# A change to a kernel

A Trainium2 kernel in raw Bass. Each change is traced through the code before it is run; then its result is given, and at the end why.

## The inputs

The reference program's inputs, by name, type and shape:

~~~text
x: float32 [2, 64, 64, 256]
L0_conv_Wq: float32 [256, 256]
L0_conv_Wk: float32 [256, 256]
L0_conv_Wv1: float32 [256, 256]
L0_conv_Wv2: float32 [256, 256]
L0_conv_Wo: float32 [256, 256]
L0_conv_ln_agg_g: float32 [256]
L0_conv_ln_agg_b: float32 [256]
L0_conv_W1: float32 [256, 512]
L0_conv_b1: float32 [512]
L0_conv_W2: float32 [512, 256]
L0_conv_b2: float32 [256]
L0_conv_ln_out_g: float32 [256]
L0_conv_ln_out_b: float32 [256]
L1_conv_mh_in_w: float32 [1160, 256]
L1_conv_mh_conv_w: float32 [640, 1, 4]
L1_conv_mh_conv_b: float32 [640]
L1_conv_mh_dt_bias: float32 [8]
L1_conv_mh_A_log: float32 [8]
L1_conv_mh_D: float32 [8]
L1_conv_mh_norm_w: float32 [512]
L1_conv_mh_out_w: float32 [256, 512]
L1_conv_mv_in_w: float32 [1160, 256]
L1_conv_mv_conv_w: float32 [640, 1, 4]
L1_conv_mv_conv_b: float32 [640]
L1_conv_mv_dt_bias: float32 [8]
L1_conv_mv_A_log: float32 [8]
L1_conv_mv_D: float32 [8]
L1_conv_mv_norm_w: float32 [512]
L1_conv_mv_out_w: float32 [256, 512]
L1_conv_fc_w: float32 [256, 1024]
L1_conv_fc_b: float32 [256]
~~~

## The kernel

This version passes the check below. Parts that the changes do not touch are left out, as marked.

~~~python
from contextlib import ExitStack
import concourse.bass as bass
from concourse import mybir
F32 = mybir.dt.float32
F32R = mybir.dt.float32r
ALU = mybir.AluOpType
ACT = mybir.ActivationFunctionType
AX_X = mybir.AxisListType.X
P = 128
BANK = 512
B, N, E = 2, 64, 256
H = 8
DK = E // H
PAIRS = H // 2
TOK = B * N * N
KT = E // P
F = 2 * E
FT = F // P
STRIPS = 4
STRIP_D = DK // STRIPS
SPLIT = (("hi", "hi"), ("lo", "hi"), ("hi", "lo"))
EPS = 1e-5
SCALE = DK ** -0.5
# ... lines 24 to 32 left out
L = 64
CHUNK = 512
TT = CHUNK // P
SEQS = CHUNK // L
NCHUNK = TOK // CHUNK
A_LOG_MAX = 80.0
def need(eng, sem, value):
    if isinstance(value, int) and value <= 0:
        return
    eng.wait_ge(sem, value)
def need_apart(eng, passed, *waits):
    for sem, value in waits:
        need(eng, sem, value)
    eng.sem_inc(passed, 1)
class Tools:
    def __init__(self, nc, ctx, tag):
        self.nc, self.ctx, self.tag = nc, ctx, tag
    def sb(self, name, shape, dt=F32):
        return self.ctx.enter_context(self.nc.sbuf_tensor(f"{self.tag}_{name}", shape, dt))
    def banks(self, n=8):
        return [self.ctx.enter_context(self.nc.psum_tensor(f"{self.tag}_bank{i}", [P, BANK], F32)) for i in range(n)]
    def sem(self, name):
        return self.nc.alloc_semaphore(name=f"{self.tag}_{name}")
class Chain:
    def __init__(self, eng, sem, base=0):
        self.eng, self.sem, self.base, self.n = eng, sem, base, 0
# ... lines 59 to 63 left out
    def wait(self):
        self.eng.wait_ge(self.sem, self.value())
# ... lines 66 to 73 left out
def block_attention(nc, x, W, qk_dram, v_dram, out_dram):
    NB = 3
    WB = 8
# ... lines 77 to 92 stand in the diff
        sb, sem = t_.sb, t_.sem
        bank = t_.banks(NB)
        X_ = [ctx.enter_context(nc.psum_tensor(f"att_x{u}", [P, BANK], F32)) for u in range(2)]
# ... lines 96 to 102 stand in the diff
        with early:
            e_ = Tools(nc, early, "att")
            wqk = e_.sb("wqk", [P, 2, KT, E])
            wqk_ = {n: e_.sb(f"wqk_{n}", [P, 2, KT, E], F32R) for n in ("hi", "lo")}
            qk = [e_.sb(f"qk{u}", [P, 4, CHUNK]) for u in range(2)]
        att = [sb("att0", [P, B * N, N])]
# ... lines 109 to 115 stand in the diff
            xT = {n: [e_.sb(f"xT{u}_{n}", [P, KT, CHUNK], F32R) for u in range(2)] for n in ("hi", "lo")}
        att.append(sb("att1", [P, B * N, N]))
        av = [sb(f"av{u}", [P, 2, DK, N]) for u in range(2)]
        ev = [sb(f"ev{u}", [P, EB, BANK]) for u in range(2)]
# ... lines 120 to 126 stand in the diff
        summed = sem("summed")
        exped, inverted, normed = sem("exped"), sem("inverted"), sem("normed")
        turned, t_copied, t_by_dve = sem("turned"), sem("t_copied"), sem("t_by_dve")
        qk_w_loaded, v_w_loaded, w_split = sem("qk_w_loaded"), sem("v_w_loaded"), sem("w_split")
        x_loaded = [sem(f"x_loaded{u}") for u in range(NX)]
# ... lines 132 to 138 stand in the diff
        o_copied, o_stored = sem("o_copied"), [sem(f"o_stored{u}") for u in range(2)]
        v1_dram = v_dram.rearrange("(b i l) (v r h d) -> v r b h l i d", b=B, i=N, v=2, r=PAIRS, h=2)[0]
        v2_dram = v_dram.rearrange("(b l j) (v r h d) -> v r b h l j d", b=B, l=N, v=2, r=PAIRS, h=2)[1]
# ... lines 142 to 144 left out
        T_ = [[X_[0][:, :], X_[1][:, :]], part[1:3]]
        Q_ = [b[:, :] for b in bank] + part
        x_rows = x.rearrange("(g t p) c -> g p t c", t=TT, p=P)
        qk_out = qk_dram.rearrange("(m p) t -> p m t", p=P)
        v_out = v_dram.rearrange("(g t p) c -> g p t c", t=TT, p=P)
# ... lines 150 to 155 left out
        NC = PAIRS * B
# ... lines 157 to 162 left out
        INVERT_AT = {exp_step[k * JK + JK - 1] + 2: k for k in range(NK)}
# ... lines 164 to 169 stand in the diff
                if u < 2 * XN:
                    need(sp, transposed, 2 * (u - NX) + 2)
                    sp.dma_start(xin[u % NX][:, :, :], x_rows[u % XN]).then_inc(x_loaded[u % NX], 16)
            def load_q(n):
                need(sp, scored, n * NG)
                for b in range(B):
                    sp.dma_start(q[b * 64:(b + 1) * 64, :],
                                 qk_dram[n * 64:(n + 1) * 64, b * N * N:(b + 1) * N * N]).then_inc(q_loaded, 16)
# ... lines 178 to 189 stand in the diff
            def load_v1(c, half):
                for h2 in range(2):
                    sp.dma_start(v1[half][h2 * N:(h2 + 1) * N, :, :],
                                 v1_dram[c // 2, c % 2, h2][:, half * (N // 2):(half + 1) * (N // 2)])\
                        .then_inc(v1_loaded[half], 16)
            def store(c, e):
                pr, b = c // 2, c % 2
                sp.wait_ge(o_copied, c * N + (e + 1) * EB)
                rows = out_dram[pr * 2 * DK:(pr + 1) * 2 * DK, b * N * N + e * EB * N:b * N * N + (e + 1) * EB * N]
# ... lines 199 to 201 left out
            load_x(0)
            for m, name in enumerate(("Wq", "Wk")):
                sp.dma_start(wqk[:, m], W[name].rearrange("(k p) n -> p k n", p=P)).then_inc(qk_w_loaded, 16)
            load_x(1)
            for m, name in enumerate(("Wv1", "Wv2")):
# ... lines 207 to 213 stand in the diff
            load_k(0, 0)
            load_k(0, 1)
# ... lines 216 to 243 stand in the diff
                    sp.wait_ge(v2_in_sb, c + 1)
# ... lines 245 to 253 stand in the diff
                        load_v1(c + 1, 0 if e == 7 else 1)
                    if c % 2 == 0 and n + 1 < PAIRS and e == 9:
                        load_q(n + 1)
                        load_k(n + 1, 0)
                        load_k(n + 1, 1)
            for u in range(2):
                sp.wait_ge(o_stored[u], 16 * STRIP_D * (B * PAIRS * N // EB // 2))
        PIECES = [(lo, min(lo + BANK // N, DD)) for lo in range(0, DD, BANK // N)]
        NP = len(PIECES)
        def product(eng, t, v2, d0, d1):
            a = att[t // STEPS % 2][:, t % STEPS * 2:t % STEPS * 2 + 2, :]
            return eng.tensor_tensor(av[t % 2][:, :, d0:d1, :], a.unsqueeze(2).broadcast_to((P, 2, d1 - d0, N)),
                                     v2.unsqueeze(1).broadcast_to((P, 2, d1 - d0, N)), ALU.mult)
        def wait_for_att(eng, t):
            if t == 0:
                eng.wait_ge(t_by_dve, N // JB // 2)
                eng.wait_ge(v_done, XN * TT)
            if t % STEPS == 0:
# ... lines 272 to 279 stand in the diff
            def norm(n, k):
                pool.wait_ge(inverted, n * NK + k + 1)
                v = raw[:, k * JK:(k + 1) * JK, :, :]
                pool.tensor_tensor(v, v, rinv[:, k * JK:(k + 1) * JK, :].unsqueeze(3).broadcast_to((P, JK, 2, N)),
                                   ALU.mult).then_inc(normed, 1)
            for t in range(XN):
                for e in range(2):
                    pool.wait_ge(qk_by[e], 2 * t + 2)
                pool.dma_start(qk_out[:, :, t * CHUNK:(t + 1) * CHUNK], qk[t % 2][:, :, :]).then_inc(qk_stored[t % 2], 16)
            for v in range(XN):
                if v in SUM_BESIDE:
# ... lines 291 to 297 stand in the diff
                wait_for_att(pool, t)
# ... lines 299 to 301 left out
                product(pool, t, v2sb[c % 2][:, :, :], DD, DK).then_inc(av_by_pool, 1)
                if n < PAIRS and m in NORM_AT:
                    norm(n, NORM_AT[m])
        @block.vector
        def _(dve):
            def least_of(n, k):
                if k == 0:
                    dve.wait_ge(s_copied, (n + 1) * NG)
                dve.tensor_reduce(least[:, k * JK:(k + 1) * JK, :], raw[:, k * JK:(k + 1) * JK, :, :], AX_X, ALU.min)\
                    .then_inc(least_found, 1)
            def invert(n, k):
                js = slice(k * JK, (k + 1) * JK)
                dve.wait_ge(exped, n * NK + k + 1)
                if n == 0 or k >= SUMS_BY_ACT:
                    dve.tensor_reduce(rsum[:, js, :], raw[:, js, :, :], AX_X, ALU.add).then_inc(summed, 1)
                    dve.wait_ge(summed, k + 1 if n == 0 else NK + (n - 1) * (NK - SUMS_BY_ACT) + k - SUMS_BY_ACT + 1)
                dve.reciprocal(rinv[:, js, :], rsum[:, js, :]).then_inc(inverted, 1)
            def copy_att(n, g):
                dve.wait_ge(turned, n * (N // JB) + g + 1)
                dve.tensor_copy(att[n % 2][:, :, g * JB:(g + 1) * JB],
                                X_[g % 2][:, :].rearrange("p (j m) -> p m j", j=JB)).then_inc(t_by_dve, 1)
            def split_w(n):
                src, loaded, parts = ((wqk[:, :, :, :], qk_w_loaded, wqk_),
                                      (wv[:, :, :, :].rearrange("p k v n -> p k (v n)"), v_w_loaded, wv_))[n]
                hi, lo = (parts[h][:] for h in ("hi", "lo"))
                dve.wait_ge(loaded, 32)
                dve.tensor_copy(hi, src).then_inc(w_split, 1)
                dve.wait_ge(w_split, 2 * n + 1)
                dve.tensor_tensor(lo, src, hi, ALU.subtract).then_inc(w_split, 1)
            def xT_lo(u):
                if u < 2 * XN:
                    for k in range(KT):
                        dve.wait_ge(xT_hi_ready, 2 * u + k + 1)
                        dve.tensor_tensor(xT["lo"][u % 2][:, k, :], T_[u // XN][k], xT["hi"][u % 2][:, k, :],
                                          ALU.subtract).then_inc(xT_lo_ready, 1)
            def evict_qk(t, m):
                if m == 1:
                    need(dve, qk_stored[t % 2], t // 2 * 16)
                dve.wait_ge(qk_done, 4 * t + m + 1)
# ... lines 341 to 349 stand in the diff
                evict_qk(t, 1)
# ... lines 351 to 367 left out
            for t in range(PAIRS * STEPS):
# ... lines 369 to 372 left out
                if first or last:
                    for i, (lo, hi) in enumerate(PIECES):
                        if first:
                            dve.wait_ge(v2_in_ps, NP * c + i + 1)
                        ins = product(dve, t, v2d[:, lo:hi], lo, hi)
# ... lines 378 to 382 left out
                if n < PAIRS and m in LEAST_AT:
                    least_of(n, LEAST_AT[m])
                if n < PAIRS and m in INVERT_AT:
                    invert(n, INVERT_AT[m])
        @block.tensor
        def _(pe):
            pe.wait_ge(ident_set, 2)
            qv = q[:, :].rearrange("p (i l) -> p l i", l=N)
            def scores(n, g):
                c = g * LB // KL
# ... lines 393 to 410 stand in the diff
                    pe.wait_ge(normed, n * NK + g // 2 + 1)
                if g >= 2:
                    pe.wait_ge(*((t_copied, t_by_dve)[g % 2], g // 2) if n == 0 else (t_copied, att_copied(n - 1) + g - 1))
                for j in range(JB):
                    mm = pe.transpose(X_[g % 2][:, j * P:(j + 1) * P],
                                      raw[:, g * JB + j].rearrange("p h l -> p (h l)"), ident[:, :])
                mm.then_inc(turned, 1)
            def row(c, i):
# ... lines 419 to 421 left out
                need(pe, o_copied, r - NB + 1)
                for s in range(STRIPS):
# ... lines 424 to 427 left out
                    mm = pe.matmul(bank[r % NB][s * M:(s + 1) * M, :], w[i // WB % 2][:, i % WB, s, :],
                                   av[r // 2 % 2][:, i % 2, s * STRIP_D:(s + 1) * STRIP_D, :], start=True, stop=True)
                mm.then_inc(i_done, 1)
            def turn_x(u):
                if u < 2 * XN:
                    pe.wait_ge(x_loaded[u % NX], u // NX * 16 + 16)
# ... lines 434 to 438 left out
                    for k in range(KT):
                        for tile in range(TT):
                            mm = pe.transpose(T_[u // XN][k][:, tile * P:(tile + 1) * P],
                                              xin[u % NX][:, tile, k * P:(k + 1) * P], ident[:, :])
# ... lines 443 to 453 left out
            def project_v(v, tile):
# ... lines 455 to 461 left out
                if r >= 0:
                    pe.wait_ge(v_by[r % 2], r // 2 + 1)
# ... lines 464 to 484 left out
            for t in range(PAIRS * STEPS):
                n, m = t // STEPS + 1, t % STEPS
                if t == 0:
                    for e in range(2):
                        pe.wait_ge(v_by[e], 2 * XN)
                for i in (0, 1):
                    row(t // (N // 2), t % (N // 2) * 2 + i)
                if n < PAIRS:
                    for g in GROUPS[m]:
                        scores(n, g)
                if n < PAIRS and m in TURN_AT:
                    turn(n, TURN_AT[m])
        @block.scalar
        def _(act):
            act.wait_ge(w_zeroed, 2)
            def copy_scores(n, g):
# ... lines 501 to 508 stand in the diff
                    if j % JK == 0:
                        act.wait_ge(least_found, n * NK + j // JK + 1)
                    for h in range(2):
                        a = raw[:, j, h, :]
                        if n == 0 or j >= SUMS_BY_ACT * JK:
                            ins = act.activation(a, a, ACT.Exp, scale=-1.0, bias=least[:, j, h:h + 1])
                        else:
                            ins = act.activation(a, a, ACT.Exp, scale=-1.0, bias=least[:, j, h:h + 1],
                                                 accum_out=rsum[:, j, h:h + 1])
                    if j % JK == JK - 1:
                        ins.then_inc(exped, 1)
# ... lines 520 to 527 stand in the diff
                act.wait_ge(v2_loaded, c * 32 + 32)
                need(act, av_by_pool, (c - 1) * (N // 2))
                act.activation(v2sb[c % 2][:, :, :], v2raw[:, DD:], ACT.Copy).then_inc(v2_in_sb, 1)
            def turn_v2(c, i):
# ... lines 532 to 537 left out
                lo, hi = PIECES[i]
                act.activation(v2d[:, lo:hi], v2raw[:, lo:hi], ACT.Copy).then_inc(v2_in_ps, 1)
            def build(c, k):
                half = k // 4
                if k % 4 == 0:
                    act.wait_ge(v1_loaded[half], c * 32 + 32)
                need(act, i_done, (c * 8 + k - 1) * WB)
                for h2 in range(2):
                    r = slice(h2 * N, (h2 + 1) * N)
                    act.activation(w[k % 2][r, :, :, h2 * 16:h2 * 16 + STRIP_D],
                                   v1[half][r, (k % 4) * WB:(k % 4 + 1) * WB, :]
                                   .rearrange("p i (s d) -> p i s d", s=STRIPS), ACT.Copy).then_inc(w_built, 1)
            def evict(c, i):
# ... lines 551 to 554 left out
                act.activation(ev[e % 2][:, i % EB, :], bank[(c * N + i) % NB][:, :], ACT.Copy).then_inc(o_copied, 1)
# ... lines 556 to 559 left out
            def xT_hi(u):
                if u < 2 * XN:
# ... lines 562 to 565 left out
                    for k in range(KT):
                        act.wait_ge(transposed, 2 * u + k + 1)
                        act.activation(xT["hi"][u % 2][:, k, :], T_[u // XN][k], ACT.Copy).then_inc(xT_hi_ready, 1)
            def evict_qk(t, m):
                if m == 0:
                    need(act, qk_stored[t % 2], t // 2 * 16)
                act.wait_ge(qk_done, 4 * t + m + 1)
# ... lines 573 to 581 stand in the diff
                xT_hi(t + 1)
                evict_qk(t, 2)
# ... lines 584 to 603 left out
            for t in range(PAIRS * STEPS):
# ... lines 605 to 618 left out
                if n < PAIRS and m in TURN_AT:
                    copy_att(n, TURN_AT[m])
                if n < PAIRS:
                    exps(n, *EXPS[m])
class Carried:
    def __init__(self, nc, ctx):
# ... lines 625 to 628 left out
        self.raw = [t_.sb(f"raw{d}", [P, n, NH]) for d in range(2)]
# ... lines 630 to 634 left out
def block_mlp(nc, x, attn_dram, W, x1, mamba, carried):
    with ExitStack() as ctx:
        t_ = Tools(nc, ctx, "mlp")
        sb, sem = t_.sb, t_.sem
        bank = t_.banks()
        WO_, HID_, OUT_ = bank[0:2], bank[2:6], bank[6:8]
# ... lines 641 to 643 left out
        wo, w1, w2 = sb("wo", [P, KT, E]), sb("w1", [P, KT, F]), sb("w2", [P, FT, E])
        b1 = sb("b1", [P, FT])
        row = {n: sb(n, [P, E]) for n in ("g1", "be1", "b2", "g2", "be2")}
        eps = sb("eps", [P, 1])
        att = [sb(f"att{u}", [P, KT, CHUNK]) for u in range(2)]
# ... lines 649 to 655 stand in the diff
        mv = [sb(f"mv{n}", [P, TT, 2]) for n in range(2)]
        std = [sb(f"std{n}", [P, TT]) for n in range(2)]
        rstd = [sb(f"rstd{n}", [P, TT]) for n in range(2)]
        wdt = sb("wdt", [P, KT, 32])
        x1T, raw_rows = sb("x1T", [P, KT, CHUNK]), sb("raw_rows", [P, P])
        win = sb("win", [P, KT, DT0])
        raw, dt, step_, dtb, nega = carried.raw, carried.dt, carried.step, carried.dtb, carried.nega
        ident_set, w_loaded, eps_set = sem("ident_set"), sem("w_loaded"), sem("eps_set")
        wo_loaded, rows_loaded = sem("wo_loaded"), sem("rows_loaded")
        in_loaded = [sem(f"in_loaded{u}") for u in range(2)]
# ... lines 666 to 672 stand in the diff
        o_stored = [sem(f"o_stored{u}") for u in range(2)]
# ... lines 674 to 687 left out
        def _(sp):
            def load(c, u):
                if c >= NCHUNK:
                    return
                need(sp, added, 2 * c - 2)
                sp.dma_start(att[u][:, :, :], attv[:, :, c * CHUNK:(c + 1) * CHUNK]).then_inc(in_loaded[u], 16)
# ... lines 694 to 708 left out
            sp.dma_start(w1[:, :, :], W["W1"].rearrange("(k p) n -> p k n", p=P)).then_inc(w_loaded, 16)
            sp.dma_start(w2[:, :, :], W["W2"].rearrange("(k p) n -> p k n", p=P)).then_inc(w_loaded, 16)
# ... lines 711 to 716 left out
            for c in range(NCHUNK):
# ... lines 718 to 723 left out
            for u in range(2):
                sp.wait_ge(o_stored[u], NCHUNK // 2 * 16)
        @block.gpsimd
        def _(pool):
# ... lines 728 to 733 stand in the diff
                    pool.tensor_copy(carried.win_hi[d][:, k], win[:, k]).then_inc(win_split, 1)
                pool.wait_ge(win_split, 2 * KT * d + KT)
                for k in range(KT):
                    pool.tensor_tensor(carried.win_lo[d][:, k], win[:, k], carried.win_hi[d][:, k], ALU.subtract)\
# ... lines 738 to 740 left out
        def _(pe):
            pe.wait_ge(ident_set, 2)
# ... lines 743 to 749 stand in the diff
                                       wo[:, k, :], start=(k == 0), stop=(k == KT - 1))
                    if t % 2:
                        mm.then_inc(wo_done, 1)
            def turn_h(c, u):
                if c >= NCHUNK:
                    return
                pe.wait_ge(h_ready, c + 1)
                for k in range(KT):
                    for t in range(TT):
                        mm = pe.transpose(WO_[k][:, t * P:(t + 1) * P], h[u][:, t, k * P:(k + 1) * P], ident[:, :])
                    mm.then_inc(h_turned, 1)
            def turn_x1(c):
# ... lines 762 to 764 left out
                pe.wait_ge(hid_ready, FT * min(c + 2, NCHUNK))
                need(pe, rows_copied, c)
                need(pe, raw_copied, 2 * c)
                for k in range(KT):
                    for t in range(TT):
                        mm = pe.transpose(HID_[k][:, t * P:(t + 1) * P], o[c % 2][:, t, k * P:(k + 1) * P], ident[:, :])
                    mm.then_inc(x1_turned, 1)
            def rows_of_dt(c):
# ... lines 773 to 777 left out
                for k in range(KT):
                    for t in range(TT):
                        mm = pe.matmul(HID_[0][t * 32:(t + 1) * 32, 0:P], wdt[:, k, :], x1T[:, k, t * P:(t + 1) * P],
                                       start=(k == 0), stop=(k == KT - 1))
                mm.then_inc(rows_done, 1)
            def turn_rows(c):
                if c < 0:
                    return
# ... lines 786 to 801 stand in the diff
                    if i == 1:
                        turn_rows(c - 2)
                need(pe, w2_added, 2 * c)
                for t in range(TT):
                    for i, k in enumerate(ORDER):
# ... lines 807 to 813 left out
                        turn_h(c + 1, 1 - u)
# ... lines 815 to 820 stand in the diff
                turn_x1(c - 2)
                mlp(c, c % 2)
            for c in (NCHUNK - 2, NCHUNK - 1):
# ... lines 824 to 827 left out
        def _(act):
# ... lines 829 to 832 left out
                act.activation(std[n][:, :], mv[n][:, :, 1], ACT.Sqrt, bias=eps[:, :]).then_inc(rooted[n], 1)
# ... lines 834 to 840 stand in the diff
                need(act, rows_done, c)
                for k in range(KT):
                    act.wait_ge(x1_turned, 2 * c + k + 1)
                    act.activation(x1T[:, k, :], HID_[k][:, :], ACT.Copy).then_inc(x1T_copied, 1)
            def copy_rows(c):
# ... lines 846 to 849 left out
                act.activation(raw_rows[:, :], HID_[0][:, 0:P], ACT.Copy).then_inc(rows_copied, 1)
            def copy_raw(c):
# ... lines 852 to 854 left out
                for d in range(2):
                    act.activation(raw[d][:, c * TT:(c + 1) * TT, :],
                                   HID_[1][:, 0:P].rearrange("p (t h) -> p t h", t=TT)[:, :, d * NH:(d + 1) * NH],
                                   ACT.Copy).then_inc(raw_copied, 1)
            def relu(c, u):
                need(act, w2_done, 2 * c)
                for i, m in enumerate(ORDER):
                    act.wait_ge(hid_done, FT * c + i + 1)
                    act.activation(hid[:, m, :], HID_[m][:, :], ACT.Relu, bias=b1[:, m:m + 1]).then_inc(hid_ready, 1)
                    if i == 0:
                        copy_rows(c - 2)
                    if i == 1:
                        copy_raw(c - 2)
                        if c + 1 < NCHUNK:
# ... lines 869 to 871 left out
            for c in range(NCHUNK):
# ... lines 873 to 881 left out
                if c == 11:
                    act.wait_ge(x_ready, 1)
                    act.activation(step_["e"][:, 0:HN, :], step_["e"][:, 0:HN, :], ACT.Exp, scale=-1.0).then_inc(e_ready, 1)
# ... lines 885 to 897 left out
        def _(dve):
# ... lines 899 to 901 left out
            def layer_norm(n, c, chain, v, out, gain, bias, done):
# ... lines 903 to 912 left out
                for t in range(TT):
                    ins = dve.tensor_scalar(out[:, t, :], v[:, t, :], mv[n][:, t, 0:1], rstd[n][:, t:t + 1],
                                            ALU.subtract, ALU.mult)
# ... lines 916 to 918 left out
            def front(c, u):
                chain = Chain(dve, f_chain, c * LINKS[0])
                dve.wait_ge(in_loaded[u], (c // 2) * 32 + 32)
                need(dve, h_turned, 2 * c - 2)
                for half in range(2):
                    dve.wait_ge(wo_done, 2 * c + half + 1)
                    s = slice(2 * half, 2 * half + 2)
                    dve.tensor_tensor(h[u][:, s, :], WO_[half][:, :].rearrange("p (t e) -> p t e", t=2),
                                      xin[u][:, s, :], ALU.add).then_inc(added, 1)
# ... lines 928 to 933 stand in the diff
                dve.wait_ge(b2_added, c + 1)
                for half in range(2):
                    dve.wait_ge(w2_done, 2 * c + half + 1)
# ... lines 937 to 942 stand in the diff
                layer_norm(1, c, chain, hb[u], o[u], row["g2"], row["be2"], o_ready)
            def softplus(c):
# ... lines 945 to 953 left out
                if c == 10:
                    dve.wait_ge(raw_copied, NCHUNK)
                    dve.tensor_tensor(s["x"], raw[0][:, 0:HN, :], per_head(dtb[0], HN), ALU.add).then_inc(dt_chain, 1)
# ... lines 957 to 959 left out
                if c == 12:
# ... lines 961 to 963 left out
                    dve.scalar_tensor_tensor(out=s["d"], in0=s["u"], scalar=-1.0, in1=s["e"],
                                             op0=ALU.add, op1=ALU.subtract).then_inc(u_ready, 1)
                if c == 14:
# ... lines 967 to 970 left out
                    dve.tensor_tensor(s["lnu"], s["lnu"], s["d"], ALU.subtract).then_inc(dt_chain, 1)
# ... lines 972 to 974 left out
                    dve.wait_ge(dt_chain, 5)
# ... lines 976 to 981 stand in the diff
                back(c, c % 2)
                softplus(c)
def block_mamba(nc, W2, x1, out, prev, carried, dt_dram):
    with ExitStack() as ctx:
        t_ = Tools(nc, ctx, "mb")
        sb, sem = t_.sb, t_.sem
        bank = t_.banks()
        PR_ = bank[0:3]
        G_ = bank[3]
        YA_, YB_ = bank[4:6], bank[6:8]
# ... lines 992 to 995 left out
        ALL = 2 * NCHUNK
# ... lines 997 to 1002 left out
        raw, dtt, step_of_dt, dtb, nega = carried.raw, carried.dt, carried.step, carried.dtb, carried.nega
# ... lines 1004 to 1010 left out
        xT_hi, xT_lo = sb("xT_hi", [P, KT, CHUNK], F32R), sb("xT_lo", [P, KT, CHUNK], F32R)
        cv = sb("cv", [P, GR, CHUNK])
# ... lines 1013 to 1018 left out
        S = sb("S", [P, PAIR, NH * L])
# ... lines 1020 to 1026 left out
        const_set, w_loaded, out_w_loaded = sem("const_set"), sem("w_loaded"), sem("out_w_loaded")
# ... lines 1028 to 1049 left out
        PARTS = [(0, HN, NT, -1), (1, 0, NT, 6)]
# ... lines 1051 to 1069 left out
        def _(sp):
# ... lines 1071 to 1084 left out
            def load_prev(c):
                if NCHUNK <= c < ALL:
                    if c == NCHUNK:
                        for u in range(2):
                            sp.wait_ge(o_stored[u], NCHUNK // 2 * 16)
                    sp.wait_ge(out_read, TT * (c - 1))
                    move("p", c, pv[c % 2], False, pv_loaded[c % 2])
            def load_decay(c):
                if c < ALL:
                    need(sp, scanned, PAIR * c)
                    for q in range(2):
                        src = dt_dram[way(c)].rearrange("(g q n) -> g q n", g=4, q=2)[c % NCHUNK // 4, q]
# ... lines 1097 to 1105 left out
            for d, w in enumerate(W2):
                sp.dma_start(cw[d][:], w["conv_w"]).then_inc(w_loaded, 16)
                sp.dma_start(cb[d][:], w["conv_b"]).then_inc(w_loaded, 16)
            for d, w in enumerate(W2):
                for dst, src in ((out_w[d], w["out_w"].rearrange("(k p) n -> p k n", p=P)),
                                 (fcw[d], w["fc_wT"].rearrange("(k p) n -> p k n", p=P)),
                                 (dskip[d][:, :], w["D"]), (normw[d][:, :], w["norm_w"])):
                    sp.dma_start(dst, src).then_inc(out_w_loaded, 16)
# ... lines 1114 to 1120 left out
            sp.dma_start(dt_dram[2].rearrange("(n p) h -> p n h", p=P), raw[1][:, :, :]).then_inc(raw_stored, 16)
# ... lines 1122 to 1145 left out
        def _(pool):
# ... lines 1147 to 1158 left out
            def inject(c):
                if c in (NCHUNK // 2, NCHUNK):
                    pool.wait_ge(dt_ready, c // (NCHUNK // 2))
# ... lines 1162 to 1178 left out
        def _(pe):
# ... lines 1180 to 1194 left out
            def turn_decay(n, b):
                _, n0, n1, _ = PARTS[n]
# ... lines 1197 to 1323 left out
        def _(act):
            def copy_x1(c):
                need(act, proj_done, NG * c)
                for k in range(KT):
                    act.wait_ge(turned, 2 * c + k + 1)
                    act.activation(xT_hi[:, k, :], PR_[(2, 0)[k]][:, :], ACT.Copy).then_inc(xT_copied, 1)
# ... lines 1330 to 1350 left out
            def copy_xtok(c):
                need(act, y_done, 4 * c)
                for p in range(PAIR):
                    act.wait_ge(xtok_done, PAIR * c + p + 1)
                    act.activation(xtok[:, p, :], PR_[XTOK_BANK[p]][:, :], ACT.Copy).then_inc(xtok_copied, 1)
            def square(c, half):
                act.wait_ge(gated, 2 * c + half + 1)
                s = slice(2 * half, 2 * half + 2)
                act.activation(zs[c % 2][:, s, :], y[:, s, :], ACT.Square).then_inc(squared, 1)
            def copy_sums(c):
                act.wait_ge(ss_done, c + 1)
                need(act, col_done, c)
                act.activation(ssr[:, :], PR_[1][:, :], ACT.Copy).then_inc(ss_copied, 1)
            def exp_negative(n):
                _, n0, n1, _ = PARTS[n]
# ... lines 1366 to 1368 left out
            def log_and_inverse(n):
                _, n0, n1, _ = PARTS[n]
# ... lines 1371 to 1375 left out
            def decay_of(n):
                _, n0, n1, _ = PARTS[n]
                act.wait_ge(prod_ready, n + 1)
                act.activation(step_of_dt["u"][:, n0:n1, :], step_of_dt["u"][:, n0:n1, :], ACT.Exp).then_inc(dA_ready, 1)
            def copy_dAT(n, b):
                _, n0, n1, _ = PARTS[n]
# ... lines 1382 to 1390 left out
            act.wait_ge(w_loaded, 16 * 4)
# ... lines 1392 to 1426 left out
        def _(dve):
# ... lines 1428 to 1439 left out
            def parts_of(n):
                d, n0, n1, _ = PARTS[n]
# ... lines 1442 to 1450 left out
            def one_plus(n):
# ... lines 1452 to 1455 left out
                dve.scalar_tensor_tensor(out=s["d"], in0=s["u"], scalar=-1.0, in1=s["e"],
                                         op0=ALU.add, op1=ALU.subtract).then_inc(u_ready, 1)
# ... lines 1458 to 1479 left out
            def tap(c, j, back):
# ... lines 1481 to 1486 left out
                src = PR_[j % 2][:, :].rearrange("p (s t) -> p s t", s=SEQS)[:, :, 0:L - back]
# ... lines 1488 to 1504 left out
            def add_skip(c, half):
# ... lines 1506 to 1508 left out
                for q in range(2):
                    dve.wait_ge(y_done, 4 * c + 2 * half + q + 1)
# ... lines 1511 to 1519 left out
            def gate(c, half):
                dve.wait_ge(y_read, 4 * c + 2 * half + 2)
                dve.wait_ge(z_silued, CT * c + 2 * half + 2)
# ... lines 1523 to 1527 left out
            def scale_out(c, t):
                if t == 0:
                    if way(c):
                        dve.wait_ge(pv_loaded[c % 2], 64 * ((c - NCHUNK) // 2 + 1))
# ... lines 1532 to 1598 left out
def build(nc, T, out):
    def scratch(name, shape):
        return nc.dram_tensor(name, shape, F32, kind="Internal").ap()
    qk = scratch("qk_t", (2 * E, TOK))
# ... lines 1603 to 1649 left out
~~~

## The check

Each version is built for the chip and then run in the instruction-level simulator with its race detector on. The run must end, and the outputs must be finite and agree with the reference within bounds. A version can fail by a data race, a semaphore race, a deadlock, NaN or inf, wrong values, a read of memory that it has not written, or a refusal by the build. The simulator fills memory that was never written with NaN and refuses most reads of bytes that still belong to an earlier tile.

## Change 1, to the kernel above

~~~diff
--- before.py
+++ after.py
@@ -77,16 +77,17 @@
     EB = 4
     DD = 22
     M = 32
+    L8 = 8
     LB = 4
     NG = N // LB
-    KL = 8
+    KL = 16
     JB = 4
     JK = 8
     NK = N // JK
     STEPS = N
     XN = TOK // CHUNK
     SUMS_BY_ACT = 5
-    NX = 4
+    NX, NV = 4, 3
     TERMS = [(k, xn, wn) for k in range(KT) for xn, wn in SPLIT]
     with ExitStack() as ctx:
         t_ = Tools(nc, ctx, "att")
@@ -96,7 +97,7 @@
         v2ps = ctx.enter_context(nc.psum_tensor("att_v2ps", [P, 3 * BANK], F32))
         ident = sb("ident", [P, P])
         q = sb("q", [P, N * N])
-        kb = [sb(f"kb{u}", [P, 2, KL, N]) for u in range(2)]
+        kb = [sb(f"kb{u}", [P, KL, N]) for u in range(2)]
         raw = sb("raw", [P, N, 2, N])
         least, rsum, rinv = sb("least", [P, N, 2]), sb("rsum", [P, N, 2]), sb("rinv", [P, N, 2])
         early = ExitStack()
@@ -109,7 +110,7 @@
         early = ExitStack()
         with early:
             e_ = Tools(nc, early, "att")
-            vs = [e_.sb(f"vs{u}", [P, TT, 2 * E]) for u in range(2)]
+            vs = [e_.sb(f"vs{u}", [P, TT, 2 * E]) for u in range(NV)]
             xin = [e_.sb(f"xin{u}", [P, TT, E]) for u in range(NX)]
             wv = e_.sb("wv", [P, KT, 2, E])
             wv_ = {n: e_.sb(f"wv_{n}", [P, KT, 2 * E], F32R) for n in ("hi", "lo")}
@@ -120,7 +121,7 @@
         v1, v2in = [sb(f"v1_{u}", [P, N // 2, DK]) for u in range(2)], sb("v2in", [P, N, DK])
         v2sb = [sb(f"v2sb{u}", [P, DK - DD, N]) for u in range(2)]
         w = [sb(f"w{u}", [P, WB, STRIPS, M]) for u in range(2)]
-        ident_set, kb_zeroed, q_loaded = sem("ident_set"), sem("kb_zeroed"), sem("q_loaded")
+        ident_set, q_loaded = sem("ident_set"), sem("q_loaded")
         k_loaded = [sem(f"k_loaded{u}") for u in range(2)]
         v1_loaded, v2_loaded = [sem(f"v1_loaded{u}") for u in range(2)], sem("v2_loaded")
         scored, s_copied, least_found = sem("scored"), sem("s_copied"), sem("least_found")
@@ -132,7 +133,8 @@
         transposed, xT_hi_ready, xT_lo_ready = sem("transposed"), sem("xT_hi_ready"), sem("xT_lo_ready")
         qk_done, v_done = sem("qk_done"), sem("v_done")
         qk_by, v_by = [[sem(f"{n}_by_{e}") for e in ("act", "dve")] for n in ("qk", "v")]
-        qk_stored, v_stored = [[sem(f"{n}_stored{u}") for u in range(2)] for n in ("qk", "v")]
+        qk_stored = [sem(f"qk_stored{u}") for u in range(2)]
+        v_stored = [sem(f"v_stored{u}") for u in range(NV)]
         v2_in_sb, v2_in_ps, v2_read = sem("v2_in_sb"), sem("v2_in_ps"), sem("v2_read")
         w_zeroed, w_built = sem("w_zeroed"), sem("w_built")
         av_by_dve, av_by_pool, i_done = sem("av_by_dve"), sem("av_by_pool"), sem("i_done")
@@ -164,6 +166,9 @@
         NORM_AT = {m + 1: k for m, k in INVERT_AT.items()}
         TURN_AT = {m + 1 + h: 2 * k + h for m, k in NORM_AT.items() for h in range(2)}
         block = ctx.enter_context(nc.Block())
+        def values_stored(eng, chunks):
+            for u in range(NV):
+                eng.wait_ge(v_stored[u], len(range(u, chunks, NV)) * 16)
         @block.sync
         def _(sp):
             def load_x(u):
@@ -178,12 +183,9 @@
             def load_k(n, c):
                 need(sp, scored, n * NG + (c - 1) * (KL // LB))
                 for b in range(B):
-                    for h2 in range(2):
-                        lo = (2 * b + h2) * DK
-                        src = qk_dram[E + n * 64 + h2 * DK:E + n * 64 + (h2 + 1) * DK,
-                                      b * N * N + c * KL * N:b * N * N + (c + 1) * KL * N]
-                        sp.dma_start(kb[c % 2][lo:lo + DK, h2, :, :], src.rearrange("p (l j) -> p l j", l=KL))\
-                            .then_inc(k_loaded[c % 2], 16)
+                    src = qk_dram[E + n * 64:E + (n + 1) * 64, b * N * N + c * KL * N:b * N * N + (c + 1) * KL * N]
+                    sp.dma_start(kb[c % 2][b * 64:(b + 1) * 64, :, :], src.rearrange("p (l j) -> p l j", l=KL))\
+                        .then_inc(k_loaded[c % 2], 16)
             def load_v2(c):
                 for h2 in range(2):
                     sp.dma_start(v2in[h2 * N:(h2 + 1) * N, :, :], v2_dram[c // 2, c % 2, h2]).then_inc(v2_loaded, 16)
@@ -207,7 +209,6 @@
                 sp.dma_start(wv[:, :, m], W[name].rearrange("(k p) n -> p k n", p=P)).then_inc(v_w_loaded, 16)
             for u in range(2, XN + 4):
                 load_x(u)
-            sp.wait_ge(kb_zeroed, 2)
             for u in range(2):
                 sp.wait_ge(qk_stored[u], XN // 2 * 16)
             load_q(0)
@@ -216,28 +217,22 @@
             for v in (4, 5, 6):
                 load_x(XN + v)
             load_k(0, 2)
-            load_x(XN + 7)
+            for v in (7, 8):
+                load_x(XN + v)
             load_k(0, 3)
-            load_k(0, 4)
-            load_x(XN + 8)
-            load_k(0, 5)
-            load_k(0, 6)
-            load_x(XN + 9)
-            load_k(0, 7)
-            load_x(XN + 10)
+            for v in (9, 10):
+                load_x(XN + v)
             load_q(1)
             load_k(1, 0)
             load_k(1, 1)
             for v in range(11, 15):
                 load_x(XN + v)
-            for u in range(2):
-                sp.wait_ge(v_stored[u], XN // 4 * 16)
+            values_stored(sp, XN // 2)
             load_v2(0)
             for half in range(2):
                 load_v1(0, half)
             load_x(XN + 15)
-            for u in range(2):
-                sp.wait_ge(v_stored[u], XN // 2 * 16)
+            values_stored(sp, XN)
             for c in range(NC):
                 n = c // 2 + 1
                 if c + 1 < NC:
@@ -245,9 +240,8 @@
                     sp.wait_ge(v2_in_ps, 3 * c + 3)
                     load_v2(c + 1)
                 for e in range(N // EB):
-                    if c % 2 == 0 and n < PAIRS:
-                        for k in {0: (2, 3), 1: (4, 5), 2: (6,), 3: (7,)}.get(e, ()):
-                            load_k(n, k)
+                    if c % 2 == 0 and n < PAIRS and e in (1, 2):
+                        load_k(n, e + 1)
                     store(c, e)
                     if c + 1 < NC and e in (7, 14):
                         sp.wait_ge(w_built, (c * 8 + (4 if e == 7 else 8)) * 2)
@@ -272,8 +266,6 @@
                 eng.wait_ge(t_copied, att_copied(t // STEPS))
         @block.gpsimd
         def _(pool):
-            for u in range(2):
-                pool.memset(kb[u][:, :, :, :], 0.0).then_inc(kb_zeroed, 1)
             make_identity(pool, ident, ident_set)
             for u in range(2):
                 pool.memset(w[u][:, :, :, :], 0.0).then_inc(w_zeroed, 1)
@@ -291,7 +283,7 @@
                     norm(0, SUM_BESIDE[v])
                 for e in range(2):
                     pool.wait_ge(v_by[e], 2 * v + 2)
-                pool.dma_start(v_out[v], vs[v % 2][:, :, :]).then_inc(v_stored[v % 2], 16)
+                pool.dma_start(v_out[v], vs[v % NV][:, :, :]).then_inc(v_stored[v % NV], 16)
             for t in range(PAIRS * STEPS):
                 n, m = t // STEPS + 1, t % STEPS
                 c = t // (N // 2)
@@ -341,9 +333,9 @@
                 dve.tensor_copy(qk[t % 2][:, m, :], Q_[(4 * t + m) % 6]).then_inc(qk_by[1], 1)
             def evict_v(v, tile):
                 if tile == 1:
-                    need(dve, v_stored[v % 2], v // 2 * 16)
+                    need(dve, v_stored[v % NV], v // NV * 16)
                 dve.wait_ge(v_done, TT * v + tile + 1)
-                dve.tensor_copy(vs[v % 2][:, tile, :], bank[(TT * v + tile) % NB][:, :]).then_inc(v_by[1], 1)
+                dve.tensor_copy(vs[v % NV][:, tile, :], bank[(TT * v + tile) % NB][:, :]).then_inc(v_by[1], 1)
             split_w(0)
             xT_lo(0)
             for t in range(XN):
@@ -393,18 +385,19 @@
                 if g == 0:
                     pe.wait_ge(q_loaded, n * 32 + 32)
                 if g * LB % KL == 0:
-                    pe.wait_ge(k_loaded[c % 2], (n * (N // KL // 2) + c // 2) * 64 + 64)
+                    pe.wait_ge(k_loaded[c % 2], (n * (N // KL // 2) + c // 2) * 32 + 32)
                 if g < 2 and n == 0:
                     pe.wait_ge(xT_lo_ready, 2 * XN)
                 elif g < 2:
                     pe.wait_ge(t_copied, att_copied(n - 1) + g - 1)
                 else:
                     pe.wait_ge(s_copied, n * NG + g - 1)
-                for l4 in range(LB):
+                for i in range(L8):
+                    l = g // 2 * L8 + i
                     for b in range(B):
-                        r = slice(b * 64, (b + 1) * 64)
-                        mm = pe.matmul(X_[g % 2][r, l4 * P:(l4 + 1) * P], qv[r, g * LB + l4, :],
-                                       kb[c % 2][r, :, (g * LB + l4) % KL, :], start=True, stop=True)
+                        r = slice((2 * b + g % 2) * DK, (2 * b + g % 2 + 1) * DK)
+                        mm = pe.matmul(X_[g % 2][b * 64:(b + 1) * 64, i * N:(i + 1) * N], qv[r, l, :],
+                                       kb[c % 2][r, l % KL, :], start=True, stop=True)
                 mm.then_inc(scored, 1)
             def turn(n, g):
                 if g % 2 == 0:
@@ -501,8 +494,8 @@
                 if g == 0:
                     need(act, turned, n * (N // JB))
                 act.wait_ge(scored, n * NG + g + 1)
-                act.activation(raw[:, :, :, g * LB:(g + 1) * LB],
-                               X_[g % 2][:, :].rearrange("p (l h j) -> p j h l", l=LB, h=2), ACT.Copy, scale=-SCALE)\
+                act.activation(raw[:, :, g % 2, g // 2 * L8:(g // 2 + 1) * L8],
+                               X_[g % 2][:, :].rearrange("p (l j) -> p j l", l=L8), ACT.Copy, scale=-SCALE)\
                     .then_inc(s_copied, 1)
             def exps(n, j0, j1):
                 for j in range(j0, j1):
@@ -520,8 +513,7 @@
             def copy_att(n, g):
                 act.wait_ge(turned, n * (N // JB) + g + 1)
                 if n == 1 and g == 0:
-                    for u in range(2):
-                        act.wait_ge(v_stored[u], XN // 2 * 16)
+                    values_stored(act, XN)
                 act.activation(att[n % 2][:, :, g * JB:(g + 1) * JB],
                                X_[g % 2][:, :].rearrange("p (j m) -> p m j", j=JB), ACT.Copy).then_inc(t_copied, 1)
             def turn_v2_of_pool(c):
@@ -573,9 +565,9 @@
                 act.activation(qk[t % 2][:, m, :], Q_[(4 * t + m) % 6], ACT.Copy).then_inc(qk_by[0], 1)
             def evict_v(v, tile):
                 if tile == 0:
-                    need(act, v_stored[v % 2], v // 2 * 16)
+                    need(act, v_stored[v % NV], v // NV * 16)
                 act.wait_ge(v_done, TT * v + tile + 1)
-                act.activation(vs[v % 2][:, tile, :], bank[(TT * v + tile) % NB][:, :], ACT.Copy).then_inc(v_by[0], 1)
+                act.activation(vs[v % NV][:, tile, :], bank[(TT * v + tile) % NB][:, :], ACT.Copy).then_inc(v_by[0], 1)
             xT_hi(0)
             for t in range(XN):
                 evict_qk(t, 0)
@@ -649,7 +641,8 @@
         xin = [sb(f"xin{u}", [P, TT, E]) for u in range(2)]
         h = [sb(f"h{u}", [P, TT, E]) for u in range(2)]
         hb = [sb(f"hb{u}", [P, TT, E]) for u in range(2)]
-        hT = [sb(f"hT{u}", [P, KT, CHUNK]) for u in range(2)]
+        hT = {n: [sb(f"hT{u}_{n}", [P, KT, CHUNK], F32R) for u in range(2)] for n in ("hi", "lo")}
+        w1_ = {n: sb(f"w1_{n}", [P, KT, F], F32R) for n in ("hi", "lo")}
         hid = sb("hid", [P, FT, CHUNK])
         o = [sb(f"o{u}", [P, TT, E]) for u in range(2)]
         stats = [sb(f"stats{n}", [P, TT, 6]) for n in range(2)]
@@ -666,7 +659,8 @@
         wo_done, added = sem("wo_done"), sem("added")
         moments, rooted = [sem(f"moments{n}") for n in range(2)], [sem(f"rooted{n}") for n in range(2)]
         f_chain, b_chain = sem("f_chain"), sem("b_chain")
-        h_ready, h_turned, hT_ready = sem("h_ready"), sem("h_turned"), sem("hT_ready")
+        h_ready, h_turned, hT_hi_ready, hT_lo_ready = sem("h_ready"), sem("h_turned"), sem("hT_hi_ready"), sem("hT_lo_ready")
+        w1_split = sem("w1_split")
         hid_done, hid_ready, w2_done, w2_added = sem("hid_done"), sem("hid_ready"), sem("w2_done"), sem("w2_added")
         o_ready, b2_added = sem("o_ready"), sem("b2_added")
         passed = sem("passed")
@@ -728,6 +722,12 @@
             pool.memset(eps[:, :], EPS).then_inc(eps_set, 1)
             make_identity(pool, ident, ident_set)
             pool.memset(wdt[:, :, :], 0.0).then_inc(wdt_zeroed, 1)
+            pool.wait_ge(w_loaded, 32)
+            for k in range(KT):
+                pool.tensor_copy(w1_["hi"][:, k], w1[:, k]).then_inc(w1_split, 1)
+            pool.wait_ge(w1_split, KT)
+            for k in range(KT):
+                pool.tensor_tensor(w1_["lo"][:, k], w1[:, k], w1_["hi"][:, k], ALU.subtract).then_inc(w1_split, 1)
             for d in range(2):
                 pool.wait_ge(win_loaded, 16 * d + 16)
                 for k in range(KT):
@@ -743,7 +743,7 @@
             pe.wait_ge(wo_loaded, 16)
             def times_wo(c, u):
                 pe.wait_ge(in_loaded[u], (c // 2) * 32 + 32)
-                need(pe, hT_ready, 2 * c)
+                need(pe, hT_lo_ready, 2 * c)
                 for t in range(TT):
                     for k in range(KT):
                         mm = pe.matmul(WO_[t // 2][:, (t % 2) * E:(t % 2 + 1) * E], att[u][:, k, t * P:(t + 1) * P],
@@ -786,16 +786,16 @@
                 pe.wait_ge(rows_copied, c + 1)
                 pe.transpose(HID_[1][:, 0:P], raw_rows[:, :], ident[:, :]).then_inc(raw_done, 1)
             def mlp(c, u):
-                pe.wait_ge(hT_ready, 2 * c + 2)
+                pe.wait_ge(hT_lo_ready, 2 * c + 2)
                 for i, m in enumerate(ORDER):
                     need(pe, hid_ready, FT * (c - 1) + i + 1)
                     if c >= 2 and m == 0:
                         pe.wait_ge(rows_copied, c - 1)
                     if c >= 2 and m == 1:
                         pe.wait_ge(raw_copied, 2 * (c - 1))
-                    for k in range(KT):
-                        mm = pe.matmul(HID_[m][:, :], w1[:, k, m * P:(m + 1) * P], hT[u][:, k, :],
-                                       start=(k == 0), stop=(k == KT - 1))
+                    for n, (k, xn, wn) in enumerate([(k, xn, wn) for k in range(KT) for xn, wn in SPLIT]):
+                        mm = pe.matmul(HID_[m][:, :], w1_[wn][:, k, m * P:(m + 1) * P], hT[xn][u][:, k, :],
+                                       start=(n == 0), stop=(n == 3 * KT - 1))
                     mm.then_inc(hid_done, 1)
                     if i == 0:
                         rows_of_dt(c - 2)
@@ -815,6 +815,7 @@
             times_wo(0, 0)
             turn_h(0, 0)
             pe.wait_ge(w_loaded, 32)
+            pe.wait_ge(w1_split, 2 * KT)
             for c in range(NCHUNK):
                 if c + 1 < NCHUNK:
                     times_wo(c + 1, 1 - c % 2)
@@ -834,7 +835,7 @@
             def copy_hT(c, u):
                 for k in range(KT):
                     act.wait_ge(h_turned, 2 * c + k + 1)
-                    act.activation(hT[u][:, k, :], WO_[k][:, :], ACT.Copy).then_inc(hT_ready, 1)
+                    act.activation(hT["hi"][u][:, k, :], WO_[k][:, :], ACT.Copy).then_inc(hT_hi_ready, 1)
             def copy_x1T(c):
                 if c < 0:
                     return
@@ -928,6 +929,12 @@
                 dve.wait_ge(added, 2 * c + 2)
                 layer_norm(0, c, chain, h[u], h[u], row["g1"], row["be1"], h_ready)
                 dve.wait_ge(h_ready, c + 1)
+            def low_of_hT(c, u):
+                if c < NCHUNK:
+                    for k in range(KT):
+                        dve.wait_ge(hT_hi_ready, 2 * c + k + 1)
+                        dve.tensor_tensor(hT["lo"][u][:, k, :], WO_[k][:, :], hT["hi"][u][:, k, :], ALU.subtract)\
+                            .then_inc(hT_lo_ready, 1)
             def back(c, u):
                 chain = Chain(dve, b_chain, c * LINKS[1])
                 dve.tensor_tensor(hb[u][:, :, :], h[u][:, :, :], wide(row["b2"]), ALU.add).then_inc(b2_added, 1)
@@ -937,6 +944,8 @@
                     s = slice(2 * half, 2 * half + 2)
                     dve.tensor_tensor(hb[u][:, s, :], OUT_[half][:, :].rearrange("p (t e) -> p t e", t=2),
                                       hb[u][:, s, :], ALU.add).then_inc(w2_added, 1)
+                    if half == 0:
+                        low_of_hT(c + 1, 1 - u)
                 dve.wait_ge(w2_added, 2 * c + 2)
                 need(dve, o_stored[u], (c // 2) * 16)
                 need(dve, x1_turned, 2 * (c - 1))
@@ -976,6 +985,7 @@
                     dve.wait_ge(nega_chain, 6)
                     dve.tensor_tensor(s["u"], dt[0][:, 0:HN, :], per_head(nega[0], HN), ALU.mult).then_inc(prod_ready, 1)
             front(0, 0)
+            low_of_hT(0, 0)
             for c in range(NCHUNK):
                 if c + 1 < NCHUNK:
                     front(c + 1, 1 - c % 2)
~~~

### Trace

1. The diff, in order.
   - Constants: `KL` 8 to 16, new `L8 = 8`, new `NV = 3`.
   - `kb` loses its head dimension. `vs` gets three buffers. `kb_zeroed` goes, and `v_stored` becomes three semaphores.
   - `values_stored` is new. `load_k` has two DMAs of 64 partitions, and the SP order of `load_k`/`load_x` changes.
   - The pool memset of `kb` goes. `vs[v % NV]` appears in the pool store and both `evict_v`.
   - `scores` and `copy_scores` now treat one head and eight `l` per group.
   - MLP: `hT` and `w1_` become F32R hi/lo pairs. Semaphores `hT_hi_ready`, `hT_lo_ready`, `w1_split` are new, as are the pool split, six matmuls per hidden tile, and DVE `low_of_hT`.

2. `kb` contents. Is every byte written now that the memset is gone? Each load writes `kb[c % 2][b * 64:(b + 1) * 64, :, :]` for b = 0, 1: 128 partitions × 16 × 64, the whole tensor. `k_loaded` gains 32 per chunk. PE waits when `g * 4 % 16 == 0`, with `(n * 2 + c // 2) * 32 + 32`: n=0 c=0 32, c=2 64, n=1 c=0 96, n=3 c=3 256. Eight loads per buffer give 256, so the counts agree.

3. Overwriting `kb`. `load_k(n, c)` needs `n * 16 + (c - 1) * 4`. Chunk 2 at n=0 waits for 4, the groups of chunk 0 (g = 0..3, l = 0..15). Chunk 3 waits for 8. `load_k(1,0)` waits for 12, the end of chunk 2. No overwrite precedes its reader.

4. Score indices. `l = g // 2 * 8 + i`: g=0,1 give 0..7, g=7 gives 24..31 in chunk 1, g=15 gives 56..63 in chunk 3 with `l % 16` 8..15. The row slice `(2 * b + g % 2) * 32` starts at 0/64 for head 0 and 32/96 for head 1, matching the order b, h, d of `q` and `kb`. The copy reads `p (l j) -> p j l`, shape [128,64,8], into `raw[:, :, g % 2, g // 2 * 8:...]`, the same shape. All 16 groups cover both heads and all l.

5. Do the two row tiles collide in PSUM? b=0 writes partitions 0..63 and b=1 writes 64..127 of one bank. The Trainium skill, "PSUM — Partial Sum Buffer", places the measured collision at one bank × quadrant, and these quadrants differ. Groups g and g+1 use different banks; g and g+2 use the same row tiles, with `s_copied` at `n * NG + g - 1` between them. Every matmul is a lone `start=True`, so cleared bits harm nothing. "TensorE: Matmul & The Clock Gate" allows operand starts at 0/32/64/96.

6. Triple buffer `vs`. Chunk v=3 returns to slot 0 and waits `3 // 3 * 16 = 16`; v=15 waits 80, with five earlier stores (0,3,6,9,12). Can two stores on one semaphore be in flight together? The next store needs `v_by`, whose evictions waited for the previous full count, so no. `values_stored(…, 8)` waits 48, 48, 32; for 16 chunks 96, 80, 80. Eight chunks hold the 4096 tokens of b=0 that `load_v2(0)` and `load_v1(0, …)` read.

7. The memory overlay moves, since `early` buffers are reused. Assuming stack order in KiB from the second early start: `vs` 0-24, `xin` 24-40, `wv` 40-44, `wv_` 44-52, `xT` 52-68. Afterwards: `att1` 0-32, `av0` 32-48, `av1` 48-64, `ev` 64-80, `v1` 80-88, `v2in` 88-96, `v2sb` 96-101, `w` 101-109. `w`, zeroed at the start, and `v1`/`v2in`, loaded mid-phase, stay above 68.
   Who guards `av0` on `xin`/`wv_`? `wait_for_att` has `eng.wait_ge(v_done, XN * TT)`, after all PE reads. `ev0` meets `xT_lo[1]`: its evictions follow PE rows, themselves after `v_by` 32. `att1` on `vs`/`xin`: ACT now waits `values_stored(act, XN)`. All new overlaps are closed. `kb` gives back 8 KiB and `vs` takes 8, so early peak does not grow.

8. Does SP stall in the pair loop? At e=1 it waits scored 16+4 before `store(0,1)`. Undrained `ev` stops `o_copied` at 12, which by itself still lets PE finish t=6. At e=2 it waits for 24, with `o_copied` up to 16, and PE finishes the rows of t=8. The previous order demanded 4 groups at e=0 (PE through the rows of t=4) and 8 at e=1 (through t=6). The new demands are later, and groups 0..7 now need only chunks 0 and 1. No stall here.

9. The V phase. `load_k(0,2)` needs scored 4 with x up to XN+6. The previous order reached 6 with x up to XN+7 and 10 with XN+8. New `load_k(0,3)` needs 8 with XN+8, covered by the 10. The demand of 4 at XN+6 rests on left-out lines 464-484. The former 16 groups by XN+10 make an earlier start likely, but that is not shown.

10. MLP weights. Pool waits `w_loaded` 32, both DMAs in full, writes hi for two k, waits `w1_split` 2, then writes lo, reaching 4. PE waits `w1_split, 2 * KT` = 4 before the first `mlp`. The forms copy and subtract into F32R, as for `carried.win_hi`/`win_lo`. Six matmuls have start at n=0 and stop at n=5.

11. `hT` and WO banks. ACT writes hi k; DVE waits `hT_hi_ready` 2c+k+1, then reads `WO_[k]`, while ACT may read only the other bank. PE overwrites WO after `hT_lo_ready` 2c in `times_wo(c)`, which covers DVE's last read of chunk c-1. Reuse of slot u: chunk c+1's turn is issued inside `mlp(c)` after the hidden matmuls of c-1. DVE takes one PSUM and one SBUF input, legal. The added space is 8 + 8 KiB in a pool of roughly 100 KiB plus carried weights.

12. A cycle in `back`? DVE waits in `low_of_hT(c + 1)` for ACT's copy before computing block c's second moments. PE issues `turn_h(c + 1)` inside `mlp(c)`, needing `h_ready` from `front(c + 1)`, which DVE ran first. `times_wo(c + 1)` needs lo of chunk c, produced in `back(c - 1)` or in the prologue. ACT's position of `copy_hT(c + 1)` relative to the second root is in left-out lines 873-881. Were the root first, the two would block each other; the printed lines do not show this.

13. Weighing: counts, indices, overlays and banks close. Two orders rest on unseen lines, each a possible deadlock. The riskiest new access is the DVE read of `WO_[k]`, closed by `need(pe, hT_lo_ready, 2 * c)`. The forecast is a pass, with deadlock as the remaining risk.

Verdict before the run: it passes the check (chance of passing: 77 in 100).

### Result

The version passed the check. It also gave the right result on a Trainium2 chip.

## Why change 1 passed

A near version failed with a data race:

~~~text
PsumBankConflict: PSUM bank conflict (core 0): PE WRITE(att_x0) and the earlier PE WRITE(att_x0) both use PSUM bank 3, partitions 0-31, and nothing orders them: the earlier instruction is PE instruction #591 and engine PE is only synchronized with PE instructions through #572. PSUM collision: two Tensor Engine matmuls from different row tiles (stationary operands at SBUF partitions 0 and 32, tiling mode 32x64) write the same PSUM bank quadrant (partitions 0-63 and 0-63) without ordering. The PE array runs different row tiles of one tiling mode concurrently; on trn2 this is NRT error 1004 (PSUM_COLLISION) at 4 or more fp32 columns per matmul and silently wrong sums at 1-2 columns.
[cut]
~~~

From that version to this one:

~~~diff
--- before.py
+++ after.py
@@ -78,4 +78,5 @@
     DD = 22
     M = 32
+    L8 = 8
     LB = 4
     NG = N // LB
@@ -392,11 +393,10 @@
                 else:
                     pe.wait_ge(s_copied, n * NG + g - 1)
-                for l4 in range(LB):
+                for i in range(L8):
+                    l = g // 2 * L8 + i
                     for b in range(B):
-                        for h2 in range(2):
-                            r = slice((2 * b + h2) * DK, (2 * b + h2 + 1) * DK)
-                            mm = pe.matmul(X_[g % 2][b * 64:(b + 1) * 64, l4 * P + h2 * N:l4 * P + (h2 + 1) * N],
-                                           qv[r, g * LB + l4, :], kb[c % 2][r, (g * LB + l4) % KL, :],
-                                           start=True, stop=True)
+                        r = slice((2 * b + g % 2) * DK, (2 * b + g % 2 + 1) * DK)
+                        mm = pe.matmul(X_[g % 2][b * 64:(b + 1) * 64, i * N:(i + 1) * N], qv[r, l, :],
+                                       kb[c % 2][r, l % KL, :], start=True, stop=True)
                 mm.then_inc(scored, 1)
             def turn(n, g):
@@ -495,6 +495,6 @@
                     need(act, turned, n * (N // JB))
                 act.wait_ge(scored, n * NG + g + 1)
-                act.activation(raw[:, :, :, g * LB:(g + 1) * LB],
-                               X_[g % 2][:, :].rearrange("p (l h j) -> p j h l", l=LB, h=2), ACT.Copy, scale=-SCALE)\
+                act.activation(raw[:, :, g % 2, g // 2 * L8:(g // 2 + 1) * L8],
+                               X_[g % 2][:, :].rearrange("p (l j) -> p j l", l=L8), ACT.Copy, scale=-SCALE)\
                     .then_inc(s_copied, 1)
             def exps(n, j0, j1):
~~~

The easiest place to break is `scores`. Each matmul now contracts only the 32 partitions of one head, so heads 0 and 1 are different row tiles. The slice `(2 * b + g % 2) * DK` ties the head to the group's parity, and `X_[g % 2]` ties the bank to it too. Score matmuls into `att_x0` therefore start at operand partitions 0 and 64, and those into `att_x1` at 32 and 96. Inside a bank, the two row tiles write `b * 64:(b + 1) * 64`, which share no quadrant.

The near version looped `for h2 in range(2)` inside one group and wrote both heads to `X_[g % 2][b * 64:(b + 1) * 64, ...]`. The message names this: operands at partitions 0 and 32, both writing partitions 0-63 of `att_x0`, bank 3, with nothing ordering them. Disjoint columns did not help. The rule is in the message and in the skill's PSUM page: different row tiles of one tiling mode may not write one bank and quadrant at the same time.

The kernel before the change contracted 64 partitions over a zero-padded `kb`, so each output half had one row tile. The copy follows the new layout: `raw[:, :, g % 2, g // 2 * L8:...]` takes one head and eight `l`. The chip run also gave the right result.

The trace in hindsight. The forecast was right. Step 5 decided it, finding disjoint quadrants within a bank and different banks for g and g+1. It never compared the two heads' row tiles explicitly, and step 13 named the `WO_[k]` read as the riskiest access instead.

Step 7 is false in "`kb` gives back 8 KiB": each `kb` was 2 × 8 × 64 × 4 bytes and is now 16 × 64 × 4, 4 KiB both times, so nothing is returned. "early peak does not grow" is false too: the second early set grows from 60 to 68 KiB, still under the 109 KiB of the later buffers.

Step 9 rested on left-out lines, step 12 likewise, and step 8 needs the unprinted `GROUPS`. The pass settles these deadlock doubts.

To carry over. When a matmul's contraction is cut to fewer partitions so that heads become separate row tiles, list for each PSUM bank and quadrant which operand start partitions write it without a wait between them; disjoint columns do not separate them.
